# A change to a kernel

A Trainium2 kernel in raw Bass for eight cores. Each change is traced through the code before it is run; then its result is given, and at the end why.

## The inputs

From the reference program:

~~~python
kernel_name = 'mk_xattn_seq_d2_seqx_r4_b6f3cc'
~~~

The reference program's inputs, by name, type and shape, before any split over the cores:

~~~text
x: float32 [8, 512, 256]
ctx_1024: float32 [8, 1601, 256]
mask_SxS_fc0: float32 [512, 512]
L0_xattn_wq: float32 [256, 256]
L0_xattn_wk: float32 [256, 256]
L0_xattn_wv: float32 [256, 256]
L0_xattn_wo: float32 [256, 256]
L0_xattn_bo: float32 [256]
L0_xattn_gq: float32 [256]
L0_xattn_gkv: float32 [256]
L1_xattn_attn_ln_w: float32 [256]
L1_xattn_attn_ln_b: float32 [256]
L1_xattn_q_w: float32 [256, 256]
L1_xattn_q_b: float32 [256]
L1_xattn_k_w: float32 [256, 256]
L1_xattn_v_w: float32 [256, 256]
L1_xattn_v_b: float32 [256]
L1_xattn_o_w: float32 [256, 256]
L1_xattn_o_b: float32 [256]
L1_xattn_cross_ln_w: float32 [256]
L1_xattn_cross_ln_b: float32 [256]
L1_xattn_cq_w: float32 [256, 256]
L1_xattn_cq_b: float32 [256]
L1_xattn_ck_w: float32 [256, 256]
L1_xattn_cv_w: float32 [256, 256]
L1_xattn_cv_b: float32 [256]
L1_xattn_co_w: float32 [256, 256]
L1_xattn_co_b: float32 [256]
L1_xattn_mlp_ln_w: float32 [256]
L1_xattn_mlp_ln_b: float32 [256]
L1_xattn_fc1_w: float32 [1024, 256]
L1_xattn_fc1_b: float32 [1024]
L1_xattn_fc2_w: float32 [256, 1024]
L1_xattn_fc2_b: float32 [256]
~~~

## The kernel

This version passes the check below. Parts that the changes do not touch are left out, as marked.

~~~python
from contextlib import ExitStack
import concourse.bass as bass
import concourse.mybir as mybir
CORES = 8
P = 128
S, D = 512, 256
H, DH = 16, 16
KV = 1601
F = 1024
NHALF = 2
HQ = S // NHALF
HT = HQ // P
GH = 8
NG = H // GH
GW = GH * DH
VH = DH + 1
DC = D // P
FC = F // P
NQT = S // P
KVT = -(-KV // P)
SCALE = DH ** -0.5
EPS_RMS, EPS_LN = 1e-6, 1e-5
NPAR = 2
PW = P // NPAR
PB = GH // 2 // NPAR
NB = H // NPAR
CK_PARTS = [0, 0, 1]
CQ_PARTS = [0, 1, 0]
# ... lines 29 to 34 left out
K_PARTS = [0, 0, 0, 1, 1, 2]
Q_PARTS = [0, 1, 2, 0, 1, 0]
# ... lines 37 to 39 left out
PH = 4
NPASS = GH // PH
ST = 2
MAX_ROWS = PH * HT
HB = 512 // HQ
# ... lines 45 to 47 left out
NP = 2
# ... lines 49 to 72 left out
class Signal:
    def __init__(self, sem, unit=1):
        self.sem, self.unit, self.value = sem, unit, 0
    def next(self, times=1):
        self.value += self.unit * times
        return self.sem, self.value
class Use:
    def __init__(self, bank, reader, full, read, before):
        self.bank, self.reader, self.full, self.read, self.before = bank, reader, full, read, before
class Ring:
    def __init__(self, first, full, read):
        self.first, self.full, self.read = first, full, read
        self.count, self.last = 0, [None] * len(full)
# ... lines 86 to 89 left out
        self.last[i] = one.read
# ... lines 91 to 99 left out
        self.steps = -(-self.KT // ST)
L0, SELF, CROSS = Stage("L0", 0, KV, False), Stage("self", 1, S, True), Stage("cross", 2, KV, False)
# ... lines 102 to 110 left out
        self.st, self.half, self.first = STAGES[n // (NHALF * NG)], n // NG % NHALF, n % NG == 0
# ... lines 112 to 114 left out
        self.slot = n % NSLOT
UNITS = [Unit(n) for n in range(len(STAGES) * NHALF * NG)]
class Pass:
    def __init__(self, n):
        self.n, self.unit, self.part = n, UNITS[n // NPASS], n % NPASS
        self.st, self.half = self.unit.st, self.unit.half
# ... lines 121 to 124 left out
    def head(self, j):
        return self.part * PH + j
    def tiles(self, i):
        return range(i * ST, min(i * ST + ST, self.st.KT))
PASSES = [Pass(n) for n in range(len(UNITS) * NPASS)]
# ... lines 130 to 138 stand in the diff
    def __init__(self, step=None, fills=(), smalls=()):
        self.step, self.prev = step, None
        self.maxima, self.max_end, self.max_late = [], None, False
        self.mids, self.smalls, self.fills = [], list(smalls), list(fills)
        self.gelu, self.loads, self.hats = None, [], []
        self.act_loads = False
        self.times = 1
        self.norm_x, self.bias, self.start_x, self.bounds = False, False, False, False
    def jobs(self):
        return self.mids + self.smalls + self.fills
# ... lines 149 to 152 left out
def timeline():
    slots, at = [], {}
    def gap(*fills, smalls=()):
        slots.append(Slot(None, fills, smalls))
        return slots[-1]
    def steps(some):
# ... lines 159 to 162 left out
    def near(u, k):
        n = UNITS[u].st.steps
        return at[u * NPASS + k // n, k % n]
    def maxima(one, some):
        some = [x if isinstance(x, tuple) else (x, 1) for x in some]
        total, n, done, taken = sum(x for _, x in some), len(one.maxima), 0, 0
        for slot, weight in some:
# ... lines 170 to 178 left out
    def key(o, i):
# ... lines 180 to 190 left out
    key(1, 0).norm_x = True
# ... lines 192 to 200 left out
    gap(smalls=[Job("max", of=PASSES[0])]).loads += [("row", 0), ("row", 1), ("late", 0, 8)]
# ... lines 202 to 218 left out
    def lead(n):
        steps = PASSES[n].st.steps
# ... lines 221 to 228 left out
    for t, kind in ((0, "oT"), (2, "out"), (4, "hT"), (6, "k"), (8, "q")):
# ... lines 230 to 236 left out
    gap(cross_keys[3], smalls=[Job("sums", unit=UNITS[3])])
    gap(cross_keys[4], smalls=[Job("oT", L0, 1)])
    gap(*cross_keys[5:8], smalls=[Job("out", L0, 1)])
    gap(smalls=[Job("hT", L0, 1)])
    gap(smalls=[Job("k", L0, 1)])
    gap(smalls=[Job("q", L0, 1)]).loads += [("keys", SELF, 0, 0), ("self_ones",)]
# ... lines 243 to 245 left out
    gap(smalls=[Job("max", of=PASSES[8])])
# ... lines 247 to 265 left out
    near(7, 2).max_late = True
    for slot in slots[-7:]:
        slot.times = 1 if slot.fills else 2
    gap(smalls=[Job("max", of=PASSES[16])])
# ... lines 270 to 276 left out
    for u in (8, 9, 10):
        near(u + 1, 1).smalls.insert(0, Job("sums", unit=UNITS[u]))
    for t, job in ((3, Job("sums", unit=UNITS[7])), (5, Job("oT", SELF, 1)), (7, Job("out", SELF, 1)), (10, Job("hT", SELF, 1)),
                   (12, Job("q", SELF, 1))):
        near(8, t).smalls.append(job)
    near(9, 1).loads += [("queries", 10), ("queries", 11)]
    near(11, 0).smalls.append(Job("oT", CROSS, 0))
# ... lines 284 to 292 stand in the diff
    gap(Job("fc2", CROSS, 0, t=0))
    gap(Job("fc2", CROSS, 0, t=1), smalls=[Job("hT", CROSS, 1)])
    gap(*[Job("fc1", CROSS, 1, m=m) for m in range(0, FC, 2)])
    for i in range(HT):
        gap(Job("fc2", CROSS, 1, t=i))
    gap()
    for before, slot in zip(slots, slots[1:]):
        slot.prev = before.step
    return slots
def build(nc, a, out):
    ctx = ExitStack()
    with ctx:
        def sb(name, shape, dt=F32):
            return ctx.enter_context(nc.sbuf_tensor(name, shape, dt))
        def sem(name):
            return ctx.enter_context(nc.semaphore(name))
        def signal(name, unit=1):
            return Signal(sem(name), unit)
        def signals(name, n, unit=1):
# ... lines 312 to 332 left out
        x_cur = sb("x_cur", [P, NHALF, HT, D])
        x_res = sb("x_res", [P, NHALF, HT, D])
        x_hat = sb("x_hat", [P, HT, D])
        hT = sb("hT", [P, NHALF, DC, HQ])
# ... lines 337 to 347 left out
        q_bias = sb("q_bias", [P, DC])
        cross_bias = sb("cross_bias", [P, DC])
# ... lines 350 to 358 left out
        bound = sb("bound", [P, 2, 2 * DC])
# ... lines 360 to 362 left out
        total = sb("total", [P, 2])
        query_up = sb("query_up", [P, 2])
        score_scale = sb("score_scale", [P, 2])
        query_scale = sb("query_scale", [P, 2, DC])
        NTT = KVT + NQT
        neg_half = sb("neg_half", [P, NTT])
        stats = sb("stats", [P, NTT, 6])
        mean_var = sb("mean_var", [P, NTT, 2])
        spread = sb("spread", [P, 2, NTT])
# ... lines 372 to 377 stand in the diff
        neg_max = sb("neg_max", [P, MAX_ROWS])
        max_parts = sb("max_parts", [P, NPART * MAX_ROWS], BF16)
        max_rows = sb("max_rows", [NPART * MAX_ROWS, P], BF16)
        neg_parts = sb("neg_parts", [P, 2 * MAX_ROWS], F16)
        neg_rows = sb("neg_rows", [2 * MAX_ROWS, P], F16)
        recip = sb("recip", [P, HT, GH])
# ... lines 384 to 401 left out
        SC = {L0: 0, CROSS: 1}
        fc1 = mask_q.rearrange("p t k -> p (t k)").rearrange("p (c f) -> p c f", c=DC)
        fc2 = mask_k.rearrange("p t q -> p (t q)").rearrange("p (c d) -> p c d", c=FC)
# ... lines 405 to 409 left out
        psum = ctx.enter_context(nc.psum_tensor("psum", [P, 8, 512], F32))
# ... lines 411 to 414 left out
        small_ring = s_ring
        slots = timeline()
        masked, pool_masked, late_exp = signal("mask_added"), signal("mask_added_pool"), signal("masked_exp_done")
        pv_done = signal("weighted_sums_added")
# ... lines 419 to 424 stand in the diff
        stored_alone = [signals(f"tail_part_stored{i}_", NPART, 16) for i in range(NTP)]
        ring_size = {"c": NCP, "t": NTP, "x": NXP}
        hi_made = signal("first_part_made")
        bound_step, power_made, scale_step = signal("bound_step"), signal("power_made"), signal("scale_step")
        biased = signal("values_biased")
        hat_made, t_rstd_made, res_made = signal("tail_hat_made"), signal("tail_rstd_made"), signal("residual_made")
# ... lines 431 to 434 left out
        pv_at, done_at, max_at, ready_at, o_at, jobs = {}, {}, {}, {}, {}, {}
        ring_use, ring_last = {"c": 0, "t": 0, "x": 0}, {}
        slot_of, steps = {}, []
        for slot in slots:
# ... lines 439 to 455 left out
            for job in slot.jobs():
# ... lines 457 to 460 left out
                if job.split:
# ... lines 462 to 464 left out
                    if job.ring == "t":
                        job.proj = t_proj[:, i]
                        job.parts = (t_pairs if job.two else t_parts)[:, i]
                    else:
                        job.parts = (c_parts if job.ring == "c" else x_parts)[:, i]
                    job.ring_before = ring_last.get((job.ring, i))
                    if job.two:
                        job.hi_at, job.parts_at = hi_made.next(), parts_made.next()
# ... lines 473 to 481 stand in the diff
                    job.width = job.chunk[1] if job.kind == "key" else 512
                if job.kind in ("bound", "total"):
                    job.bound_at, job.power_at = bound_step.next(), power_made.next()
                if job.kind == "value" and job.st is CROSS or job.kind == "v":
                    job.biased_at = biased.next()
# ... lines 487 to 493 left out
        def the(kind, st, half=None):
            return jobs[kind, st, half][0]
        def sums_job(n):
            return [job for job in jobs["sums", None, None] if job.unit.n == n][0]
        def halves(st, half):
            n = st.index * NHALF + half - 1
            return (STAGES[n // NHALF], n % NHALF) if n >= 0 else None
        order = [("L0", 0), ("L0", 1)]
        for slot in slots:
# ... lines 503 to 518 left out
        bias_made, cross_biased = sem("query_bias_made"), sem("cross_bias_made")
# ... lines 520 to 522 left out
        queries_scaled = {st: sem(f"queries_scaled_{st.name}") for st in (L0, CROSS)}
        neg_hi_made = signal("neg_first_part_made")
        xn_made = sem("xn_made")
        self_ones, cross_ones = sem("ones_set_self"), [sem(f"ones_set_cross{g}") for g in range(NG)]
        y_stored = sem("y_stored")
# ... lines 528 to 533 stand in the diff
            eng.sem_inc(waited[name], 1)
        tile_src = [(c_tok[0:L0.rows[t], t, :], L0.rows[t]) for t in range(KVT)]
        tile_src += [(x_res[:, t // HT, t % HT, :], P) for t in range(NQT)]
        x_tiles = [[KVT + h * HT + t for t in range(HT)] for h in range(NHALF)]
        pieces = [x_tiles[0]] + T_GROUPS + [x_tiles[1]]
# ... lines 539 to 541 left out
        rstd_at = [rstd_made.next() for _ in pieces]
        hat_at = [piece_hat.next() for _ in pieces]
        early = [("w", "L0_xattn_wk"), ("w", "L0_xattn_wq"), ("col", "L0_xattn_gkv"), ("col", "L0_xattn_gq"), ("w", "L0_xattn_wv"),
                 ("row", "L0_xattn_gq"), ("row", "L0_xattn_bo")]
        first_loaded = {one: sem(f"loaded_{one[0]}_{one[1]}") for one in early}
# ... lines 547 to 560 left out
        def cut(slot, i, n=4):
            some = slot.maxima
            if slot.max_late:
                return some if i == n - 1 else []
            return some[-(-len(some) * i // n):-(-len(some) * (i + 1) // n)]
        def bank(use):
            return psum[:, use.bank]
# ... lines 568 to 570 left out
        with nc.Block() as block:
            @block.sync
            def _(sp):
# ... lines 574 to 580 left out
                def load_piece(i):
                    ts = pieces[i]
                    if i in PX:
                        h = PX.index(i)
                        sp.dma_start(x_res[:, h], a["x"][h * HQ:(h + 1) * HQ, :].rearrange("(t p) d -> p t d", p=P)).then_inc(piece_loaded[i], 16)
# ... lines 586 to 589 left out
                def load_keys(st, g, piece, some=range(len(K_PARTS))):
# ... lines 591 to 602 left out
                    for n, i in enumerate(some):
                        part = K_PARTS[i] if st is SELF else CK_PARTS[i % len(CK_PARTS)]
# ... lines 605 to 608 left out
                        if st is SELF:
                            h0 = g * GH + piece * PH
                            src = k_dram[st.index][part, h0 * DH:(h0 + PH) * DH, :].rearrange("(h d) t -> d h t", d=DH)
                            dst = keys_self[i * DH:(i + 1) * DH, h0:h0 + PH, :]
                        else:
# ... lines 614 to 616 left out
                            dst = keys(st)[row0:row0 + DH, g * GH // NPAR:(g + 1) * GH // NPAR, k0:k1]
# ... lines 618 to 631 left out
                def load_queries(unit):
# ... lines 633 to 636 left out
                    if unit.st is SELF:
                        for i in Q_ORDER:
                            part = Q_PARTS[i]
# ... lines 640 to 645 left out
                    for r in CQ_ORDER:
                        part = CQ_PARTS[r]
# ... lines 648 to 654 left out
                def store_parts(job):
                    if job.alone:
                        for part, made in enumerate(job.made_at):
                            sp.wait_ge(*made)
                            settle(sp, "sp")
                            if job.kind == "k":
                                dst = k_dram[SELF.index][part, :, job.half * HQ:(job.half + 1) * HQ].rearrange("(o p) t -> p o t", o=NG)
                            else:
                                dst = q_dram[job.st.index + 1][job.half][:, part]
# ... lines 664 to 668 left out
                    if job.kind == "key":
                        o, (c0, cw) = job.o, job.chunk
                        dst = k_dram[job.st.index][:, o * P:(o + 1) * P, c0:c0 + cw].rearrange("a p t -> p a t")
                        sp.dma_start(dst, job.parts[:, :, 0:cw]).then_inc(job.stored_at[0][0], 16)
                    else:
                        dst = q_dram[L0.index][job.half].rearrange("p a g t -> p (a g t)")
                        sp.dma_start(dst, job.parts.rearrange("p a t -> p (a t)")).then_inc(job.stored_at[0][0], 16)
                def load_max_rows(job):
                    unit, part = job.of.unit, job.of.part
                    sp.wait_ge(*job.use.read)
                    if unit.st is not SELF:
                        n = 2 * PB * HT
                        for e in range(NPAR):
                            d = queries_h[e * PW + KP:e * PW + KM, unit.slot, part * PB:(part + 1) * PB, :]
                            dst = bass.AP(tensor=d.tensor, offset=d.offset, ap=[list(d.ap[0]), [P, PB * HT], [1, P]])
# ... lines 684 to 686 left out
                    dst = bass.AP(tensor=d.tensor, offset=d.offset, ap=[list(d.ap[0]), [P, MAX_ROWS], [1, P]])
# ... lines 688 to 742 left out
            def _(pool):
# ... lines 744 to 802 left out
                    nc.gpsimd.tensor_tensor(x_res[:, h], x_cur[:, h], out_b["L0"].unsqueeze(1).broadcast_to([P, HT, D]),
                                            ALU.add).then_inc(res_made.sem, 1)
                def add_mask(slot, c):
                    one, i = slot.step
                    pool.wait_ge(*slot.uses[c].read)
                    dst = probs[:, slot.n % NP, c * 512:(c + 1) * 512].rearrange("p (j q) -> p j q", j=HB)
# ... lines 809 to 818 left out
                for slot in slots:
# ... lines 820 to 839 left out
                    for job in slot.fills:
                        if job.kind == "query0" and job.half:
                            start_x(job.half)
                        if job.kind == "v":
                            pool.wait_ge(*job.use.read)
                            for t in range(HT):
                                dst = values_self[:, :, job.half * HT + t, :, 0:DH]
                                last = nc.gpsimd.tensor_tensor(dst, dst, by_head(row["L1_xattn_v_b"]), ALU.add)
                            last.then_inc(biased.sem, 1)
                        if job.kind == "value" and job.st is CROSS:
                            pool.wait_ge(*job.use.read)
                            for i, t in enumerate(job.ts):
                                r = CROSS.rows[t]
                                dst = values_ctx[0:r, :, t, :, 0:DH]
                                last = nc.gpsimd.tensor_tensor(dst, dst, by_head(row["L1_xattn_cv_b"][0:r]), ALU.add)
                            last.then_inc(biased.sem, 1)
                    if slot.step and slot.step[0].n == 3 and slot.step[1] == 2:
# ... lines 857 to 859 left out
                        pool.wait_ge(*jobs["value", L0, None][-1].use.full)
# ... lines 861 to 873 left out
            def _(dve):
# ... lines 875 to 877 left out
                def start_norm(i):
# ... lines 879 to 892 left out
                    dve.wait_ge(*step_at[i][1])
                    nc.vector.tensor_tensor(spread[:, 0, t0:t1], mean_var[:, t0:t1, 0], mean_var[:, t0:t1, 0], ALU.mult).then_inc(norm_step.sem, 1)
                    dve.wait_ge(*step_at[i][2])
                    nc.vector.scalar_tensor_tensor(out=spread[:, 1, t0:t1], in0=spread[:, 0, t0:t1], scalar=EPS_RMS, in1=mean_var[:, t0:t1, 1],
# ... lines 897 to 902 stand in the diff
                            dve.wait_ge(*job.hi_at)
                            nc.vector.tensor_tensor(f, bank(job.use)[:, 0:cw], p[:, 0, :], ALU.subtract).then_inc(rest_step.sem, 1)
# ... lines 905 to 911 stand in the diff
                        dve.wait_ge(*job.second_at)
                        nc.vector.tensor_tensor(p[:, 2, :], f, p[:, 1, :], ALU.subtract).then_inc(parts_made.sem, 1)
                        return
                    dve.wait_ge(*job.hi_at)
                    if job.kind == "q":
                        nc.vector.tensor_tensor(job.parts[:, 1, :], job.proj, job.parts[:, 0, :], ALU.subtract).then_inc(parts_made.sem, 1)
                        return
                    b, s = bank(job.use), SC[job.st]
                    if job.kind == "key":
                        nc.vector.scalar_tensor_tensor(out=job.parts[:, 1, 0:cw], in0=b[:, 0:cw], scalar=key_scale[:, s, job.o:job.o + 1],
                                                       in1=job.parts[:, 0, 0:cw], op0=ALU.mult, op1=ALU.subtract).then_inc(parts_made.sem, 1)
# ... lines 923 to 928 left out
                    dve.wait_ge(*job.parts_at)
                    dve.sem_inc(job.use.read[0], 1)
                def power_of_two(ap):
                    i = ap.bitcast(I32)
                    nc.vector.tensor_scalar(i, i, POWER_OF_TWO, None, ALU.bitwise_and).then_inc(scale_step.sem, 1)
                    dve.wait_ge(*scale_step.next())
                def take_bound(job):
                    use, b, s = job.use, bank(job.use), SC[job.st]
                    dve.wait_ge(*use.full)
                    out_k, out_q = bound[:, s, 0:DC], bound[:, s, DC:2 * DC]
                    k_unit = D / K_BOUND ** 2
                    if job.st is L0:
                        nc.vector.tensor_scalar(out_q, b[:, DC:2 * DC], D * SCALE ** 2, None, ALU.mult).then_inc(scale_step.sem, 1)
                        dve.wait_ge(*scale_step.next())
                        nc.vector.tensor_scalar(out_k, b[:, 0:DC], k_unit, TINY, ALU.mult, ALU.add).then_inc(use.read[0], 1)
                    else:
                        nc.vector.tensor_scalar(token_max[:, 1:2], b[:, 2 * DC:2 * DC + 1], k_unit, None, ALU.mult).then_inc(scale_step.sem, 1)
                        dve.wait_ge(*scale_step.next())
                        nc.vector.tensor_scalar(out_k, b[:, 0:DC], token_max[:, 1:2], TINY, ALU.mult, ALU.add).then_inc(use.read[0], 1)
                    dve.wait_ge(*use.read)
                    dve.sem_inc(bound_step.sem, 1)
                def take_query_bound(job):
                    use, b, s = job.use, bank(job.use), SC[job.st]
                    dve.wait_ge(*use.full)
                    dve.wait_ge(vec_made, 6)
                    nc.vector.tensor_scalar(bias_sq[:, 1, :], bias_sq[:, 0, :], 2 * SCALE ** 2, None, ALU.mult).then_inc(scale_step.sem, 1)
                    dve.wait_ge(*scale_step.next())
                    nc.vector.scalar_tensor_tensor(out=bound[:, s, DC:2 * DC], in0=b[:, DC:2 * DC], scalar=4 * D * SCALE ** 2, in1=bias_sq[:, 1, :],
                                                   op0=ALU.mult, op1=ALU.add).then_inc(use.read[0], 1)
# ... lines 958 to 983 left out
                def take_maxima(some, steps):
                    for item in some:
                        use, st, half = item.use, item.of.st, item.of.half
                        c0, cw = st.chunks[item.chunk]
                        dve.wait_ge(*use.full)
                        dst = part_max[:, item.of.n % 2, item.col:item.col + 1]
                        if st.masked:
                            if item is first_self.maxima[0]:
                                dve.wait_ge(masks_loaded, 32)
                            settle(dve, "dve")
                            m = mask_q[:, half * HT + item.qt, c0:c0 + cw]
                            op = nc.vector.tensor_tensor_reduce(junk[:, use.bank - SB, 0:cw], bank(use)[:, 0:cw], m, 1.0, LOWEST, ALU.add, ALU.max, dst)
                        else:
                            op = nc.vector.tensor_reduce(dst, bank(use)[:, 0:cw], AX.X, ALU.max)
                        op.then_inc(use.read[0], 1)
                        if steps:
                            split_maxima(*steps.pop(0))
                def split_maxima(one, step):
# ... lines 1002 to 1010 left out
                    if one.st is not SELF:
                        neg = neg_max[:, :].rearrange("p (a x) -> p a x", a=NPAR)
                        hi, lo = [neg_parts[:, :].rearrange("p (a r x) -> p r a x", a=NPAR, r=2)[:, i] for i in range(2)]
                        if step == 1:
                            dve.wait_ge(*max_step.next())
                            nc.vector.tensor_scalar(hi, neg, 1.0 / MAX_UNIT, None, ALU.mult).then_inc(neg_hi_made.sem, 1)
                        if step == 2:
                            dve.wait_ge(*neg_hi_made.next())
# ... lines 1019 to 1021 left out
                    if step == 1:
                        dve.wait_ge(*max_step.next())
                        nc.vector.tensor_copy(max_parts[:, 0:n], neg_max[:, :]).then_inc(max_first.sem, 1)
                    if step == 2:
                        dve.wait_ge(*max_first.next())
                        nc.vector.tensor_tensor(neg_max[:, :], neg_max[:, :], max_parts[:, 0:n], ALU.subtract).then_inc(max_rest.sem, 1)
                    if step == 3:
                        dve.wait_ge(*max_rest.next())
                        nc.vector.tensor_copy(max_parts[:, n:2 * n], neg_max[:, :]).then_inc(max_second.sem, 1)
                    if step == 4:
                        dve.wait_ge(*max_second.next())
                        nc.vector.tensor_tensor(max_parts[:, 2 * n:3 * n], neg_max[:, :], max_parts[:, n:2 * n], ALU.subtract).then_inc(max_ready.sem, 1)
                def add_mask(slot, c):
                    one, i = slot.step
                    use = slot.uses[c]
                    dve.wait_ge(*use.full)
                    dst = bank(use).rearrange("p (j q) -> p j q", j=HB)
                    m = mask_k[:, one.tiles(i)[c // TB], one.half * HQ:(one.half + 1) * HQ]
# ... lines 1040 to 1046 stand in the diff
                        return
                    if job.kind in ("bound", "total"):
                        if job.st is CROSS:
                            (take_bound if job.kind == "bound" else take_total)(job)
                        return
                    if job.reader == "dve":
                        dve.wait_ge(*use.full)
# ... lines 1054 to 1060 left out
                    if job.kind == "sums":
# ... lines 1062 to 1064 left out
                        dve.wait_ge(*recip_made.next())
                        before = halves(unit.st, unit.half)
                        if before and unit.first:
                            dve.wait_ge(*the("oT", *before).use.full)
                        dst = o_tok[:, :, unit.g * GW:(unit.g + 1) * GW].rearrange("p t (j d) -> p t j d", j=GH)
                        nc.vector.tensor_tensor(dst, v[:, :, :, 0:DH], recip[:, :, :].unsqueeze(3).broadcast_to([P, HT, GH, DH]),
                                                ALU.mult).then_inc(use.read[0], 1)
                    if job.kind == "out":
                        dve.wait_ge(*res_at[job.st.name, job.half])
                        x = x_cur[:, job.half]
                        nc.vector.tensor_tensor(x, b.rearrange("p (t d) -> p t d", t=HT), x_res[:, job.half], ALU.add).then_inc(use.read[0], 1)
# ... lines 1076 to 1080 left out
                    if job.kind == "fc2":
                        dve.wait_ge(*res_at["mlp", job.half])
                        nc.vector.tensor_tensor(x_cur[:, job.half, job.t], b[:, 0:D], x_res[:, job.half, job.t], ALU.add).then_inc(use.read[0], 1)
                def tail_norm(job, step):
                    if step == 0:
                        dve.wait_ge(*job.use.read)
                        settle(dve, "dve")
                        for t in range(HT):
                            last = nc.vector.bn_stats(t_stats[:, t, :], x_cur[:, job.half, t, :])
                        last.then_inc(t_step.sem, 1)
                    if step == 1:
                        dve.wait_ge(*job.norm_at[0])
                        settle(dve, "dve")
                        for t in range(HT):
                            last = nc.vector.bn_aggr(t_mean_var[:, t, :], t_stats[:, t, :])
                        last.then_inc(t_step.sem, 1)
                    if step == 2:
                        dve.wait_ge(*job.norm_at[1])
                        nc.vector.tensor_scalar(t_spread[:, :], t_mean_var[:, :, 1], EPS_LN, None, ALU.add).then_inc(t_step.sem, 1)
                    if step == 3:
# ... lines 1101 to 1106 stand in the diff
                    for t in range(HT):
                        last = nc.vector.tensor_scalar(x_hat[:, t, :], x_cur[:, job.half, t, :], t_mean_var[:, t, 0:1], t_rstd[:, t:t + 1],
                                                       ALU.subtract, ALU.mult)
                    last.then_inc(hat_made.sem, 1)
# ... lines 1111 to 1128 left out
                deferred, split, norm, norms = [], None, None, [job for slot in slots for job in slot.jobs() if job.kind == "out"]
                for slot in slots:
                    if slot.norm_x:
                        start_norm(PX[1])
                    if slot.bias:
                        dve.wait_ge(w_late, 16 * n_late)
# ... lines 1135 to 1141 stand in the diff
                    while steps and not slot.maxima:
                        split_maxima(*steps.pop(0))
                    take_maxima(cut(slot, 0), steps)
                    for job in deferred:
                        rest(job)
                    for c in adds:
                        add_mask(slot, c)
# ... lines 1149 to 1163 stand in the diff
                            split_maxima(split, k)
                        split = None
                    for job in slot.late():
                        if job.reader == "dve":
                            small(job)
                        if job.kind == "out":
                            norm = job
                    deferred = slot.late()
            @block.scalar
            def _(act):
# ... lines 1174 to 1177 left out
                def exps(slot, slot_before, held):
                    one, i = slot.step
                    n = slot.n
                    if n >= NP:
                        act.wait_ge(*pv_at[steps[n - NP]])
# ... lines 1183 to 1186 left out
                    def exp(c):
                        use = slot.uses[c]
                        act.wait_ge(*slot.masked.get(c, use.full))
                        if one.st is SELF:
                            nc.scalar.activation(weights_of(c), bank(use)[0:rows_of(c)], ACT.Exp).then_inc(use.read[0], 1)
                        else:
                            r = rows_of(c)
                            nc.scalar.activation(weights_of(c), bank(use)[0:r], ACT.Exp,
                                                 scale=score_scale[0:r, SC[one.st]:SC[one.st] + 1]).then_inc(use.read[0], 1)
                    def copy(c):
                        use = slot.uses[c]
                        act.wait_ge(*use.full)
                        nc.scalar.activation(weights_of(c), bank(use)[0:rows_of(c)], ACT.Copy).then_inc(use.read[0], 1)
                    def mids():
                        for job in slot.mids:
                            work(job)
                    if slot.pooled:
# ... lines 1204 to 1208 left out
                        mids()
                        copy(b)
                        exp(2)
                        masked_exp(slot, a)
                    else:
# ... lines 1214 to 1228 stand in the diff
                    if job.kind == "xturn":
                        act.wait_ge(first_loaded["col", "L0_xattn_gq"], 16)
                        for c in range(DC):
                            last = nc.scalar.activation(hT[:, job.half, c, :], b[:, c * HQ:(c + 1) * HQ], ACT.Copy, scale=col["L0_xattn_gq"][:, c:c + 1])
                        last.then_inc(use.read[0], 1)
                    if job.kind == "turn":
                        act.wait_ge(first_loaded["col", "L0_xattn_gkv"], 16)
                        t0, t1 = job.ts[0] * P, min(job.ts[-1] * P + P, KV)
                        nc.scalar.activation(c_norm[:, job.c, t0:t1], b[:, 0:t1 - t0], ACT.Copy,
                                             scale=col["L0_xattn_gkv"][:, job.c:job.c + 1]).then_inc(use.read[0], 1)
                    if job.split:
                        if job.ring == "x" and job.ring_before is None:
                            act.wait_ge(mask_step, 2 * NPART * NQT)
                        if job.ring_before:
                            for at_ in job.ring_before:
                                act.wait_ge(*at_)
                        cw = job.width
# ... lines 1246 to 1266 stand in the diff
                            if job is jobs["key", job.st, None][0]:
                                act.wait_ge(keys_scaled[job.st], 1)
                            nc.scalar.activation(job.parts[:, 0, 0:cw], b[:, 0:cw], ACT.Copy,
                                                 scale=key_scale[:, SC[job.st], job.o:job.o + 1]).then_inc(hi_made.sem, 1)
                        else:
                            act.wait_ge(queries_scaled[L0], 1)
                            for o in range(DC):
                                last = nc.scalar.activation(job.parts[:, 0, o * HQ:(o + 1) * HQ], b[:, o * HQ:(o + 1) * HQ], ACT.Copy,
                                                            scale=query_scale[:, SC[L0], o:o + 1])
                            last.then_inc(hi_made.sem, 1)
# ... lines 1277 to 1287 left out
                    if job.kind == "oT":
                        before = halves(job.st, job.half)
                        if before:
                            act.wait_ge(*the("out", *before).use.full)
                        nc.scalar.activation(oT[:, :, :].rearrange("p c t -> p (c t)"), b, ACT.Copy).then_inc(use.read[0], 1)
                    if job.kind == "hT":
                        if job.st is L0:
                            act.wait_ge(*the("query0", L0, job.half).use.full)
                        else:
                            act.wait_ge(*the("q", STAGES[job.st.index - 1], job.half).use.full)
                        if job.st is SELF:
                            act.wait_ge(*the("v", L0, job.half).use.full)
                        for c in range(DC):
                            last = nc.scalar.activation(hT[:, job.half, c, :], b[:, c * HQ:(c + 1) * HQ], ACT.Identity,
                                                        bias=ln_b[job.st][:, c:c + 1], scale=ln_w[job.st][:, c:c + 1])
                        last.then_inc(use.read[0], 1)
                    if job.kind == "fc1":
                        for i in range(2):
# ... lines 1306 to 1311 stand in the diff
                    for t in pieces[i]:
                        src, r = tile_src[t]
                        last = nc.scalar.activation(src, src, ACT.Copy, scale=rstd[0:r, t:t + 1])
# ... lines 1315 to 1322 stand in the diff
                        exps(slot, last_masked, held)
                        held = []
# ... lines 1325 to 1331 stand in the diff
                            held.append(job)
                        else:
                            work(job)
                    if slot.act_loads:
                        for part in range(NPASS):
                            for i, k in enumerate(K_PARTS):
                                for h in range(NHALF):
                                    act.wait_ge(*the("k", L0, h).stored_at[k])
# ... lines 1340 to 1343 left out
                                nc.scalar.dma_start(keys_self[i * DH:(i + 1) * DH, h0:h0 + PH, :], src).then_inc(self_key_at[NG - 1, part][0], 16)
                    if slot.gelu is not None:
                        n = FC // 2
                        act.wait_ge(*jobs["fc1_early", CROSS, 0][(slot.gelu + 1) * n // 2 - 1].use.read)
# ... lines 1348 to 1350 left out
            def _(pe):
                loaded = set()
                pe.wait_ge(ident_made, 6)
                def pair_scores(slot, k):
# ... lines 1355 to 1362 left out
                    for b in range(HB):
                        j = one.part * PB + b
                        for e, use in enumerate(uses):
# ... lines 1366 to 1369 left out
                            if b == HB - 1:
                                mm.then_inc(use.full[0], 1)
# ... lines 1372 to 1417 left out
                def weighted_sums(one, i, which=range(ST)):
                    unit, st, of, part = one.unit, one.st, slot_of[one.n, i], one.part
# ... lines 1420 to 1632 left out
~~~

## The check

Each version is built for the chip and then run in the instruction-level simulator with its race detector on. The run must end, and the outputs must be finite and agree with the reference within bounds. A version can fail by a data race, a semaphore race, a deadlock, NaN or inf, wrong values, a read of memory that it has not written, or a refusal by the build. The simulator fills memory that was never written with NaN and refuses most reads of bytes that still belong to an earlier tile.

## Change 1, to the kernel above

~~~diff
--- before.py
+++ after.py
@@ -130,9 +130,10 @@
 class Job:
     def __init__(self, kind, st=None, half=None, **more):
         self.kind, self.st, self.half, self.more = kind, st, half, more
+        self.by_act = kind == "out" and st is SELF and half == 0
         self.split = kind in ("key", "query0", "q", "k")
         self.two = kind in ("key", "query0") or kind == "q" and st is SELF
-        self.reader = "dve" if kind in ("sums", "out", "max", "fc1_early", "fc2", "key", "query0", "query_bound", "bound", "total", "k") else "act"
+        self.reader = "dve" if kind in ("sums", "out", "max", "fc1_early", "fc2", "key", "query0", "query_bound", "bound", "total", "k", "q") else "act"
     def __getattr__(self, name):
         return self.more[name]
 class Slot:
@@ -284,9 +285,9 @@
     near(11, 2).smalls.append(Job("out", CROSS, 0))
     near(11, 4).smalls.append(Job("hT", CROSS, 0))
     early = [Job("fc1_early", CROSS, 0, m=m) for m in range(0, FC, 2)]
-    for i in (0, 1, 2):
-        near(11, (6, 8, 11)[i]).smalls.append(early[i])
-    gap().gelu = 0
+    for i in (0, 1):
+        near(11, 5 + i).smalls.append(early[i])
+    gap(early[2]).gelu = 0
     gap(early[3], smalls=[Job("sums", unit=UNITS[11])])
     gap(smalls=[Job("oT", CROSS, 1)]).gelu = 1
     gap(smalls=[Job("out", CROSS, 1)])
@@ -372,6 +373,7 @@
         rstd = sb("rstd", [P, NTT])
         t_spread = sb("t_spread", [P, HT])
         t_rstd = sb("t_rstd", [P, HT])
+        t_shift = sb("t_shift", [P, HT])
         t_stats = sb("t_stats", [P, HT, 6])
         t_mean_var = sb("t_mean_var", [P, HT, 2])
         part_max = sb("part_max", [P, 2, MAX_ROWS * L0.NCH])
@@ -419,6 +421,7 @@
         o_moved = signal("sums_moved")
         max_ready = signal("max_parts_ready")
         rest_step = signal("projection_rest")
+        proj_made = signal("query_projection_made")
         rest_made, parts_made = signal("second_part_made"), signal("last_part_made")
         stored = {"c": signals("first_parts_stored", NCP, 16), "t": signals("tail_parts_stored", NTP, 16),
                   "x": signals("cross_parts_stored", NXP, 16)}
@@ -473,9 +476,10 @@
                         job.made_at = [job.hi_at, job.parts_at]
                     else:
                         job.rest_at, job.second_at, job.parts_at = rest_step.next(), rest_made.next(), parts_made.next()
-                        if job.kind == "k":
-                            job.hi_at = hi_made.next()
-                        job.made_at = [job.hi_at if job.kind == "k" else job.use.read, job.second_at, job.parts_at]
+                        job.hi_at = hi_made.next()
+                        job.made_at = [job.hi_at, job.second_at, job.parts_at]
+                    if job.kind == "q":
+                        job.proj_at = proj_made.next()
                     job.alone = job.kind in ("k", "q")
                     job.stored_at = [one.next() for one in stored_alone[i][0:len(job.made_at)]] if job.alone else [stored[job.ring][i].next()]
                     ring_last[job.ring, i] = job.stored_at
@@ -528,6 +532,7 @@
         max_step, max_first = signal("max_negated"), signal("max_first_part")
         max_rest, max_second = signal("max_rest"), signal("max_second_part")
         recip_made = signal("reciprocals_made")
+        shift_made = sem("tail_shift_made")
         gelu_done = sem("early_gelu_done")
         waited = {"dve": sem("vector_waited"), "sp": sem("sync_waited"), "act": sem("scalar_waited")}
         def settle(eng, name):
@@ -897,6 +902,22 @@
                                                    op0=ALU.add, op1=ALU.add).then_inc(norm_step.sem, 1)
                 def last_parts(job):
                     cw = job.width
+                    if job.kind == "q":
+                        if job is the("q", L0, 0):
+                            dve.wait_ge(bias_made, 1)
+                        if job is the("q", SELF, 0):
+                            dve.wait_ge(cross_biased, 1)
+                        dve.wait_ge(*job.use.full)
+                        for at_ in job.ring_before or ():
+                            dve.wait_ge(*at_)
+                        for o in range(DC):
+                            c = slice(o * HQ, (o + 1) * HQ)
+                            by, to = (SCALE, q_bias) if job.st is L0 else (query_scale[:, SC[CROSS], o:o + 1], cross_bias)
+                            last = nc.vector.tensor_scalar(job.proj[:, c], bank(job.use)[:, c], by, to[:, o:o + 1], ALU.mult, ALU.add)
+                        last.then_inc(proj_made.sem, 1)
+                        dve.wait_ge(*job.proj_at)
+                        dve.wait_ge(*job.hi_at)
+                        dve.sem_inc(job.use.read[0], 1)
                     if not job.two:
                         f, p = job.proj[:, 0:cw], job.parts[:, :, 0:cw]
                         if job.kind == "k":
@@ -905,7 +926,6 @@
                             dve.wait_ge(*job.rest_at)
                             dve.sem_inc(job.use.read[0], 1)
                         else:
-                            dve.wait_ge(*job.use.read)
                             nc.vector.tensor_tensor(f, f, p[:, 0, :], ALU.subtract).then_inc(rest_step.sem, 1)
                             dve.wait_ge(*job.rest_at)
                         nc.vector.tensor_copy(p[:, 1, :], f).then_inc(rest_made.sem, 1)
@@ -1040,7 +1060,7 @@
                     nc.vector.tensor_tensor(dst, dst, m.unsqueeze(1).broadcast_to([P, HB, HQ]), ALU.add).then_inc(masked.sem, 1)
                 def small(job):
                     use, b = job.use, bank(job.use)
-                    if job.kind in ("key", "query0", "k"):
+                    if job.kind in ("key", "query0", "k", "q"):
                         return
                     if job.kind == "query_bound":
                         take_query_bound(job)
@@ -1101,6 +1121,10 @@
                         tail_hat(job)
                 def tail_hat(job):
                     dve.wait_ge(*job.rstd_at)
+                    if job.by_act:
+                        nc.vector.scalar_tensor_tensor(out=t_shift[:, :], in0=t_mean_var[:, :, 0], scalar=-1.0, in1=t_rstd[:, :],
+                                                       op0=ALU.mult, op1=ALU.mult).then_inc(shift_made, 1)
+                        return
                     before = halves(job.st, job.half)
                     if before:
                         dve.wait_ge(*the("hT", *before).use.full)
@@ -1135,7 +1159,7 @@
                         nc.vector.tensor_scalar(q_bias[:, :], col["L1_xattn_q_b"], SCALE, None, ALU.mult).then_inc(bias_made, 1)
                     adds = list(slot.masked) if slot.step else []
                     steps = [(split, k) for k in range(5 if split.st is SELF else 3)] if split else []
-                    steps += [(norm, k) for k in range(4)] if norm else []
+                    steps += [(norm, k) for k in (0, 1, 2, None, 3)] if norm else []
                     norm = None
                     if steps:
                         split_maxima(*steps.pop(0))
@@ -1149,15 +1173,18 @@
                     take_maxima(cut(slot, 1), steps)
                     for job in slot.mids:
                         small(job)
-                    for i in (2, 3):
-                        take_maxima(cut(slot, i), steps)
+                        if job.kind == "out":
+                            for k in range(3):
+                                tail_norm(job, k)
+                    take_maxima(cut(slot, 2), steps)
+                    for job in slot.mids:
+                        if job.kind == "out":
+                            tail_norm(job, 3)
+                    take_maxima(cut(slot, 3), steps)
                     for one, step in steps:
                         split_maxima(one, step)
                     for job in slot.mids:
                         rest(job)
-                        if job.kind == "out":
-                            for k in range(4):
-                                tail_norm(job, k)
                     split = slot.max_end
                     if split and (split.st is SELF or not slot.step):
                         for k in range(5 if split.st is SELF else 3):
@@ -1214,15 +1241,19 @@
                         for c in range(len(slot.uses)):
                             exp(c)
                             if c == 1:
+                                if ends_unit(slot):
+                                    move_sums(slot.prev[0].unit)
                                 for job in held:
                                     work(job)
+                def ends_unit(slot):
+                    return slot.prev and slot.prev[0].part == NPASS - 1 and slot.prev[1] == slot.prev[0].st.steps - 1
                 def move_sums(unit):
                     act.wait_ge(*done_at[unit.n])
                     if unit.n:
                         act.wait_ge(*sums_job(unit.n - 1).use.full)
                     nc.scalar.activation(o_sum[:, :], o_ps[:, :], ACT.Copy).then_inc(o_moved.sem, 1)
                 def work(job):
-                    if job.reader != "act" and job.kind not in ("key", "query0", "k"):
+                    if job.reader != "act" and job.kind not in ("key", "query0", "k", "q"):
                         return
                     use, b = job.use, bank(job.use)
                     act.wait_ge(*use.full)
@@ -1246,21 +1277,17 @@
                         if job.kind == "q" and job.st is L0:
                             if job is the("q", L0, 0):
                                 act.wait_ge(bias_made, 1)
-                            for dst in (job.proj, job.parts[:, 0]):
-                                for o in range(DC):
-                                    last = nc.scalar.activation(dst[:, o * HQ:(o + 1) * HQ], b[:, o * HQ:(o + 1) * HQ], ACT.Identity,
-                                                                bias=q_bias[:, o:o + 1], scale=SCALE)
-                            last.then_inc(use.read[0], 1)
+                            for o in range(DC):
+                                last = nc.scalar.activation(job.parts[:, 0, o * HQ:(o + 1) * HQ], b[:, o * HQ:(o + 1) * HQ], ACT.Identity,
+                                                            bias=q_bias[:, o:o + 1], scale=SCALE)
+                            last.then_inc(hi_made.sem, 1)
                         elif job.kind == "q":
                             if job is the("q", SELF, 0):
                                 act.wait_ge(cross_biased, 1)
-                            for dst in (job.proj, job.parts[:, 0]):
-                                for o in range(DC):
-                                    last = nc.scalar.activation(dst[:, o * HQ:(o + 1) * HQ], b[:, o * HQ:(o + 1) * HQ], ACT.Identity,
-                                                                bias=cross_bias[:, o:o + 1], scale=query_scale[:, SC[CROSS], o:o + 1])
-                            last.then_inc(use.read[0], 1)
-                            act.wait_ge(*use.read)
-                            act.sem_inc(hi_made.sem, 1)
+                            for o in range(DC):
+                                last = nc.scalar.activation(job.parts[:, 0, o * HQ:(o + 1) * HQ], b[:, o * HQ:(o + 1) * HQ], ACT.Identity,
+                                                            bias=cross_bias[:, o:o + 1], scale=query_scale[:, SC[CROSS], o:o + 1])
+                            last.then_inc(hi_made.sem, 1)
                         elif job.kind == "k":
                             nc.scalar.activation(job.parts[:, 0, 0:cw], b[:, 0:cw], ACT.Copy).then_inc(hi_made.sem, 1)
                         elif job.kind == "key":
@@ -1306,6 +1333,14 @@
                             last = nc.scalar.activation(h1[:, job.half, job.m + i, :], b[:, i * HQ:(i + 1) * HQ], ACT.Gelu,
                                                         bias=fc1_b[:, job.m + i:job.m + i + 1])
                         last.then_inc(use.read[0], 1)
+                def tail_hat(job):
+                    act.wait_ge(*job.rstd_at)
+                    act.wait_ge(shift_made, 1)
+                    act.wait_ge(*the("hT", *halves(job.st, job.half)).use.full)
+                    for t in range(HT):
+                        last = nc.scalar.activation(x_hat[:, t, :], x_cur[:, job.half, t, :], ACT.Identity, bias=t_shift[:, t:t + 1],
+                                                    scale=t_rstd[:, t:t + 1])
+                    last.then_inc(hat_made.sem, 1)
                 def start_hat(i):
                     act.wait_ge(*rstd_at[i])
                     settle(act, "act")
@@ -1315,8 +1350,11 @@
                     last.then_inc(piece_hat.sem, 1)
                 for one, n in ((early[2], "L0_xattn_gkv"), (early[3], "L0_xattn_gq")):
                     nc.scalar.dma_start(col[n], a[n + "_col"]).then_inc(first_loaded[one], 16)
-                last_masked, held = None, []
+                last_masked, held, hats = None, [], []
                 for slot in slots:
+                    for job in hats:
+                        tail_hat(job)
+                    hats = [job for job in slot.jobs() if job.by_act]
                     for i in slot.hats:
                         start_hat(i)
                     if slot.step:
@@ -1325,7 +1363,7 @@
                     elif last_masked:
                         masked_exp(last_masked, POOL_MASKED[1])
                     last_masked = slot if slot.step and slot.pooled else None
-                    if slot.prev and slot.prev[0].part == NPASS - 1 and slot.prev[1] == slot.prev[0].st.steps - 1:
+                    if ends_unit(slot) and (not slot.step or slot.step[0].st is SELF):
                         move_sums(slot.prev[0].unit)
                     for job in slot.late():
                         if slot.step and job.kind == "key":
~~~

### Trace

1. Hunks in order.
 - Job: new `by_act` flag for the `out` job of SELF half 0. `q` moves to reader "dve".
 - Timeline: `fc1_early` 0 and 1 move to `near(11, 5)` and `near(11, 6)`. `early[2]` becomes a fill of the gap with `gelu = 0`.
 - New SBUF `t_shift` [128, HT], HT = 2, which is 8 bytes per partition. New semaphores `proj_made` and `shift_made`.
 - `q` jobs of L0 now take `hi_made`, as `k` does; every `q` takes a `proj_at`.
 - DVE `last_parts`: DVE computes `job.proj` from the PSUM bank and raises `use.read`.
 - DVE `small` skips `q`. DVE `tail_hat` writes `t_shift` when `by_act`.
 - Norm steps become (0, 1, 2, None, 3); norms of `mids` move earlier.
 - ACT: `move_sums` moves into the unpooled branch of `exps`. `work` of `q` writes only `parts[:, 0]`. A new ACT `tail_hat` runs at the head of the next slot.

2. `by_act`. The name SELF exists before `class Job`, since `L0, SELF, CROSS = ...` is printed earlier. `by_act` is an ordinary attribute, so `__getattr__` is not reached. Closed.

3. Early fc1. With KV = 1601, KVT = 13 and ST = 2, a CROSS pass has 7 steps, so `near(11, 5)` and `near(11, 6)` are steps of pass 22. `hT` CROSS 0 is at step 4, earlier than both. `gelu = 0` has n = FC // 2 = 4 and waits for index 1*4//2-1 = 1, whose job is at `near(11, 6)`, before the gap. `gelu = 1` waits for index 3, in the gap just before it. The list order stays 0, 1, 2, 3. `early[3]` is already a fill of the same kind. Closed on the printed lines.

4. `hi_made` counts. For an L0 `q` the build takes one `next()`, and ACT gives `last.then_inc(hi_made.sem, 1)` once. For a SELF `q` the former `act.sem_inc(hi_made.sem, 1)` becomes that same increment, so the total is one per job either way. Could a held key overtake? Held keys of slot n run inside `exps` of slot n+1, before the late jobs of n+1. The position of a `mids` job relative to a held key is partly in left-out lines. `made_at` for L0 is now [hi_at, second_at, parts_at], and the store waits for each. Counts agree.

5. `proj` and `parts` on DVE. Is `job.proj` free when DVE overwrites it? The former user of `t_proj[:, i]` read it on DVE for its last part, and `dve.wait_ge(*at_)` over `job.ring_before` waits for that part's store. A store waits for `parts_made`, raised by that last read. For a job that was the first user of its slot, `ring_before or ()` would be empty, with nothing there before. The writer of `proj` is now DVE, and `dve.wait_ge(*job.proj_at)` stands before the subtract, so the same-engine read is covered. `dve.wait_ge(*job.hi_at)` covers `parts[:, 0]`, written by ACT. Closed.

6. Operands of the new `tensor_scalar`: one PSUM tensor input `bank(job.use)[:, c]` of 256 columns, an SBUF output, and `to[:, o:o + 1]` as a [P, 1] fp32 scalar. For L0 the first scalar is an immediate, and for SELF a second [P, 1] fp32 pointer of the same dtype. Width is DC*HQ = 512. `q_bias` is guarded by `bias_made`, and `cross_bias` by `cross_biased`. The value equals the former fma up to rounding, and the remaining parts are differences from the same `proj`. Legal as written.

7. The PSUM bank of a `q` job. Can ACT and DVE be in that bank at once? ACT's side is `act.wait_ge(*use.full)`, then for o in 0, 1 an activation from `b[:, o * HQ:(o + 1) * HQ]`, the second raising `hi_made`. DVE's side is `dve.wait_ge(*job.use.full)`, then for o in 0, 1 a `tensor_scalar` from `bank(job.use)[:, c]`, the second raising `proj_made`. Only afterwards comes `dve.wait_ge(*job.hi_at)`. ACT waits for nothing that DVE raises after its read, and DVE's read waits for nothing that ACT raises. Both start from the same `use.full`.
 Does the ring wait order them? `for at_ in job.ring_before` concerns stores of the previous user, an event before both reads. `bias_made` and `cross_biased` are also earlier events.
 Concretely, for q L0 half 0: PE raises full; ACT reads columns 0 to 255 and 256 to 511 of all 128 partitions, and DVE reads the same 512 columns in the same bank. The deferred placement of `rest(job)` is a place in DVE's queue, not an order against ACT, which may still be on earlier work.

8. Is a read beside a read harmless? The Trainium skill's PSUM page says no: any two different engines among TensorE, ScalarE and VectorE in one bank and quadrant at once collide, ScalarE read with VectorE read included, with wrong data returned. It asks for a semaphore guard by bank. The other split kinds printed keep that guard: `k` and `key` have `dve.wait_ge(*job.hi_at)` before DVE reads the bank. Formerly both reads of a `q` were ACT's, and DVE read only `proj` and `parts`. The new order drops the guard. This is a bank conflict that nothing orders. Whether the race detector reports a pair of reads is not shown.

9. Release of the bank. `dve.sem_inc(job.use.read[0], 1)` follows waits on `proj_at` and `hi_at`, so PE cannot overwrite either read. One increment per use, as before. Closed.

10. ACT `tail_hat`. `t_shift` is written by DVE under `shift_made`, awaited at 1, its only value. `t_rstd` is covered by `rstd_at`. `x_hat` is free once `the("hT", L0, 1).use.full` is up. `x_cur[:, 0]` was written by DVE before `t_shift` through `norm_at`. `hat_made` now has two incrementing engines: ACT's turn follows PE's read of (L0, 1), and DVE's next turn waits for `hT` SELF 0 full, which needs ACT's increment. The chain orders them. A later overwrite of `t_rstd` follows the SELF 1 `out`, which PE issues after it has consumed `hat_made`.

11. Could ACT's wait at the slot head stall? For a `mids` job DVE runs step 3 in its own slot, before ACT's next slot. If the job is late, DVE spreads steps over the next slot's maxima while ACT stands at its head. The slot of SELF 0 `out` is in left-out lines, so no cycle can be shown.

12. `None` as a step makes no branch of `tail_norm` true in the printed lines. Norm steps for `mids` keep order 0, 1, 2, 3. The left-out head of `split_maxima` is not judged.

13. `move_sums`. For L0 and CROSS the first step of a unit has two tiles and thus several uses, so c == 1 is reached. For SELF the outer condition keeps the old place. A SELF slot that is not pooled and ends a unit would move twice, but how `pooled` is set is left out. `o_moved` is merely raised later, after two exps that need only scores.

14. Weighing. Steps 2 to 6, 9 and 10 close; 11 to 13 rest on unseen lines. Step 8 stands on printed lines, at the first `q` job: ScalarE and VectorE read one PSUM bank after the same signal with no order between them. The forecast is a bank conflict reported as a race, with doubt over whether two reads are counted.

Verdict before the run: it fails with a data race (chance of passing: 40 in 100).

### Result

The version failed with a data race.

~~~text
PsumBankConflict: PSUM bank conflict (core 0): DVE READ(psum) and the earlier Activation READ(psum) both use PSUM bank 3, partitions 0-31, and nothing orders them: the earlier instruction is Activation instruction #254 and engine DVE is only synchronized with Activation instructions through #250.
Prior Instruction I-3332 : ACT Activation wait:S[query_bias_made]>=1 out=[dt.bfloat16@t_parts_set+1536:[[3072, 128], [1, 256]]] in=[dt.float32@psum_set+1536:[[4096, 128], [1, 256]], dt.float32@q_bias_set:[[2, 128], [1, 1]], 0.25, 0] func=ActivationFunctionType.Identity 
Current Instruction I-1588 : DVE TensorScalarPtr wait:S[tail_parts_stored1]>=16 out=[dt.float32@t_proj_set+512:[[1024, 128], [1, 256]]] in=[dt.float32@psum_set+1536:[[4096, 128], [1, 256]], 0.25, dt.float32@q_bias_set:[[2, 128], [1, 1]]] op0=AluOpType.mult reverse0=False op1=AluOpType.add reverse1=False apply_transpose=False is_tensor_scalar_addr=False is_scalar_tensor_tensor=False is_tensor_tensor_scan=False negate_second_output=False 
~~~

## Trying a fix

Steps 7 and 8 found this fault. The message's Activation I-3332, waiting for `query_bias_made`, and DVE I-1588 are the first `q` job's two readers of PSUM bank 3; DVE is synchronized only through #250, not #254. `hi_at` must be awaited before DVE's bank read.

~~~diff
--- before.py
+++ after.py
@@ -909,4 +909,5 @@
                             dve.wait_ge(cross_biased, 1)
                         dve.wait_ge(*job.use.full)
+                        dve.wait_ge(*job.hi_at)
                         for at_ in job.ring_before or ():
                             dve.wait_ge(*at_)
@@ -917,5 +918,4 @@
                         last.then_inc(proj_made.sem, 1)
                         dve.wait_ge(*job.proj_at)
-                        dve.wait_ge(*job.hi_at)
                         dve.sem_inc(job.use.read[0], 1)
                     if not job.two:
~~~

ACT raises `hi_made` with its last read of the bank, so DVE's reads now follow both of ACT's, and the release still follows every read. ACT needs nothing from DVE's read, and the old code waited for ACT's `use.read` in the same function, so no cycle is expected. No count or space changes. The risks left are the moved `move_sums`, should an unpooled SELF slot end a unit, and the new ACT `tail_hat`. Chance of passing: 82 in 100.

The patched version passed the check.

The run confirms that the early `hi_at` wait orders the pair; the patched version was not run on a chip. It cures the fault and gives up only the overlap of the two reads, which was the collision itself. The `use.full` wait kept before it is redundant, since ACT waited for `use.full` before its reads; it adds no order. DVE's read of the bank for `proj` stays as the change intended.

## Why change 1 failed

The rule is from the Trainium skill's PSUM page: two engines on one bank and quadrant at once collide, ScalarE read with VectorE read included. Before the change both bank reads of a `q` were ACT's, and DVE touched only `proj` and `parts` after `use.read`. That page measured wrong data and status 1004, so a chip whose two reads overlap in time would be harmed (this kernel not run there).

The trace in hindsight. Step 7 decided it, and step 8 supplied the rule. The message settles step 8's doubt: the detector does report two reads. The DVE wait on `tail_parts_stored1` shows only that an earlier job had used its ring slot. Step 13 has one false sentence: the kernel before the change called `move_sums` after `exps`, and the new code calls it inside `exps` after `c == 1`, so for L0 and CROSS `o_moved` is raised earlier in ACT's order, not later. The exps before it also stand behind `act.wait_ge(*pv_at[steps[n - NP]])`, so they do not need only scores. This did not bear on the fault. Steps 11 to 13 rested on left-out lines (the slot of the SELF `out`, the head of `split_maxima`, how `pooled` is set), as did part of step 4; the patched version, which keeps those lines, passed, so they did not fail in the simulator.

To carry over. When a second engine is made to read a PSUM bank that another engine reads, check that a wait orders the two reads, whichever comes first, and not only each read after the matmul: ScalarE and VectorE reads of one bank and quadrant collide when they overlap in time.
